# A change to a kernel

A Trainium2 kernel in raw Bass. Each change is traced through the code before it is run; then its result is given, and at the end why.

## The inputs

From the reference program:

~~~python
kernel_name = 'mk_xattn_ffn_d1_seqx_r4_236a9b'
_drawn_inputs = setup_inputs
def setup_inputs(seed: int=0):
    np.random.seed(seed)
    _w = jnp.asarray
    def _rec_inputs():
        import jax
        import jax.numpy as jnp
        _rk = jax.random.key(seed)
        x = -0.0002928 + 1 * jax.random.normal(jax.random.fold_in(_rk, 1), (2, 1024, 256), jnp.float32)
        _lenS = 1024 - jax.random.randint(jax.random.fold_in(_rk, 7), (2,), 0, max(1, 1024 // 4) + 1, jnp.int32)
        _lenS2 = 154 - jax.random.randint(jax.random.fold_in(_rk, 8), (2,), 0, max(1, 154 // 4) + 1, jnp.int32)
        _ctx_1024P = jax.random.normal(jax.random.fold_in(_rk, 11), (2, 16, 256), jnp.float32)
        _ctx_1024c = jax.random.dirichlet(jax.random.fold_in(_rk, 511), 0.3 * jnp.ones((16,), jnp.float32), (2, 154))
        _ctx_1024t = jnp.einsum('bsk,bkd->bsd', _ctx_1024c, _ctx_1024P)
        _ctx_1024t = _ctx_1024t * jax.lax.rsqrt(jnp.mean(jnp.square(_ctx_1024t)) + 1e-12) * 0.953939
        ctx_1024 = 0.000227908 + 0.99994 * (_ctx_1024t + 0.3 * jax.random.normal(jax.random.fold_in(_rk, 611), (2, 154, 256), jnp.float32))
        return (x, ctx_1024)
    x, ctx_1024 = _rec_inputs()
    def _L0_xattn_setup():
        import jax, jax.numpy as jnp
        import numpy as np
        HEADS = 16
        key = jax.random.key(seed)
        ks = jax.random.split(key, 6)
        b, n, m, dim = (2, 512, 128, 256)
        s = dim ** (-0.5)
        return {'x': jax.random.normal(ks[0], (b, n, dim), jnp.float32), 'mem': jax.random.normal(ks[1], (b, m, dim), jnp.float32), 'Wq': jax.random.normal(ks[2], (dim, dim), jnp.float32) * s, 'Wkv': jax.random.normal(ks[3], (dim, 2 * dim), jnp.float32) * s, 'Wout': jax.random.normal(ks[4], (dim, dim), jnp.float32) * s, 'bout': jnp.zeros((dim,), jnp.float32)}
    _L0_xattn_all = _L0_xattn_setup()
    _L0_xattn_in = {k: v for k, v in _L0_xattn_all.items() if k in ('Wq', 'Wkv', 'Wout', 'bout')}
    del _L0_xattn_all
    def _L0_ffn_setup():
        import jax, jax.numpy as jnp
        import numpy as np
        key = jax.random.key(seed)
        k0, k1, k2, k3 = jax.random.split(key, 4)
        B, S, D, F, E = (8, 512, 256, 512, 8)
        x = jax.random.normal(k0, (B, S, D), dtype=jnp.float32)
        Wg = jax.random.normal(k1, (D, E), dtype=jnp.float32) * 0.02
        W1 = jax.random.normal(k2, (E, D, F), dtype=jnp.float32) * 0.02
        W2 = jax.random.normal(k3, (E, F, D), dtype=jnp.float32) * 0.02
        return {'x': x, 'Wg': Wg, 'W1': W1, 'W2': W2}
    _L0_ffn_all = _L0_ffn_setup()
    _L0_ffn_in = {k: v for k, v in _L0_ffn_all.items() if k in ('Wg', 'W1', 'W2')}
    del _L0_ffn_all
    return {'x': x, 'ctx_1024': ctx_1024, 'L0_xattn_Wq': _L0_xattn_in['Wq'], 'L0_xattn_Wkv': _L0_xattn_in['Wkv'], 'L0_xattn_Wout': _L0_xattn_in['Wout'], 'L0_xattn_bout': _L0_xattn_in['bout'], 'L0_ffn_Wg': _L0_ffn_in['Wg'], 'L0_ffn_W1': _L0_ffn_in['W1'], 'L0_ffn_W2': _L0_ffn_in['W2']}
def setup_inputs(seed=0):
    import zlib
    import numpy as np
    out = dict(_drawn_inputs(seed))
    spreads = {'L0_xattn_bout': (0.0, 0.1)}
    factors = {'L0_ffn_Wg': 4.095, 'L0_ffn_W1': 3.907, 'L0_ffn_W2': 3.83}
    for name, (base, spread) in spreads.items():
        noise = np.random.default_rng([zlib.crc32(name.encode()), seed]).standard_normal(out[name].shape)
        drawn = base * np.exp(spread * noise) if base else spread * noise
        out[name] = jnp.asarray(drawn.astype(out[name].dtype))
    for name, factor in factors.items():
        out[name] = (out[name] * factor).astype(out[name].dtype)
    return out
~~~

## The kernel

This version passes the check below. Parts that the changes do not touch are left out, as marked.

~~~python
from contextlib import ExitStack
import concourse.bass as bass
from concourse import mybir
F32 = mybir.dt.float32
BF16 = mybir.dt.bfloat16
I32 = mybir.dt.int32
U32 = mybir.dt.uint32
U16 = mybir.dt.uint16
ALU = mybir.AluOpType
ACT = mybir.ActivationFunctionType
AX = mybir.AxisListType
P = 128
NB = 2
S = 1024
M = 154
D = 256
KT = D // P
H = 16
HD = D // H
NG = 4
GH = H // NG
J = M + S
JT = -(-J // P)
JP = JT * P
QT = S // P
T = NB * S
TT = T // P
E = 8
F = 512
FT = F // P
CAP = T // E
NS = (T + E * (P - 1)) // P + 1
SCALE = float(HD) ** -0.5
EPS = 1e-5
# ... lines 35 to 41 stand in the diff
XW = 2 * D
RING = 4
NST = 3
NS = -(-NS // RING) * RING
NS_MOST = (T // P + E // 2) // RING * RING
# ... lines 47 to 49 left out
VC = 32
# ... lines 51 to 56 left out
STEPS = []
# ... lines 58 to 64 left out
NSTEP = len(STEPS)
# ... lines 66 to 75 left out
def split_at_bank(c0, c1):
    out = []
    while c0 < c1:
        c = min(c1, (c0 // 512 + 1) * 512)
        out.append((c0, c))
        c0 = c
    return out
def halves(pieces):
    cut = min(range(1, len(pieces)), key=lambda i: abs(sum(p[2] - p[1] for p in pieces[:i]) - sum(p[2] - p[1] for p in pieces[i:])))
# ... lines 85 to 91 stand in the diff
            return es.enter_context(nc.sbuf_tensor(name, shape, dt))
        def sem(name):
            return es.enter_context(nc.semaphore(name))
        xres = sb("xres", [P, TT, D])
# ... lines 96 to 98 left out
        VN = NB * JT * D
        v_all = wts[:, E * KT * F + E * FT * D - VN:].rearrange("p (b t n) -> p b t n", b=NB, t=JT)
        E_EARLY = (E * FT * D - VN) // (FT * D)
        piece = w1_sb[:, 0:NPIECES * 3 * 512 // 2].bitcast(BF16).rearrange("p (a c n) -> p a c n", a=NPIECES, c=3)
        piece_f = sb("piece_f", [P, 2304])
# ... lines 104 to 106 left out
        c0 = GH * QT * 3
        mrow = piece_f[:, c0:c0 + GH * QT].rearrange("p (h q) -> p h q", h=GH)
        c0 += GH * QT
        shift = piece_f[:, c0:c0 + GH * QT].bitcast(BF16).rearrange("p (q h c) -> p q h c", q=QT, h=GH)
        c0 += GH * QT
# ... lines 112 to 118 stand in the diff
        icol = mid[:, c0:c0 + P].bitcast(I32)
        ic2 = mid[:, c0 + P:c0 + 2 * P].bitcast(I32)
        q_st = [sb(f"q_st{i}", [SROWS, GH, S], BF16) for i in range(2)]
        k_st = [sb(f"k_st{i}", [SROWS, GH, JP], BF16) for i in range(2)]
        v_st = [sb(f"v_st{i}", [P, JT, GH, VC]) for i in range(2)]
        flat_t = sb("pbuf", [P, TT * XW])
# ... lines 125 to 131 stand in the diff
        wq_sb = flat[:, c0:c0 + KT * D].rearrange("p (k n) -> p k n", k=KT)
        c0 += KT * D
# ... lines 134 to 136 left out
        wout_sb = sb("wout_sb", [P, KT, D])
        wg_sb = sb("wg_sb", [P, KT, E])
        ident = sb("ident", [P, P])
# ... lines 140 to 144 left out
        before = sb("before", [P, P], BF16)
        ones_b = sb("ones_b", [P, P], BF16)
        seen = sb("seen", [P, P])
# ... lines 148 to 151 left out
        stats = sb("stats", [P, TT, 6])
        mv = sb("mv", [P, TT, 2])
# ... lines 154 to 159 stand in the diff
        bpeak = sb("bpeak", [P, NB, KT, 2])
        zeros_b = sb("zeros_b", [P, P], BF16)
        ps = es.enter_context(nc.psum_tensor("ps", [P, 4096], F32))
        def bank(i):
            return ps[:, 512 * i:512 * i + 512]
        st_ps = [ps[:, 1024 * i:1024 * i + 1024] for i in range(NST)]
        o_ps = ps[:, 1024 * NST:1024 * NST + 1024]
# ... lines 167 to 179 left out
        w2_small = sem("w2_small")
# ... lines 181 to 186 left out
        dve_step = sem("dve_step")
# ... lines 188 to 204 left out
        rows_sent = sem("rows_sent")
        v_in = sem("v_in")
        biased = sem("biased")
        st_ready = sem("st_ready")
        exp_done = sem("exp_done")
        mask_done = sem("mask_done")
        pv_done = sem("pv_done")
# ... lines 212 to 223 stand in the diff
        xt2_ready = sem("xt2_ready")
        xt2_done = sem("xt2_done")
        lg_ready = sem("lg_ready")
# ... lines 227 to 278 left out
        def work(n):
            a = mid[:, work_at[0]:work_at[0] + n]
# ... lines 281 to 296 stand in the diff
        def rwork(i, n):
            buf, at = route[i]
# ... lines 299 to 345 left out
        ndig = sb("ndig", [P, 4])
# ... lines 347 to 357 stand in the diff
            xr = x.rearrange("b (t p) d -> p (b t) d", p=P)
            n = TT // 4
            for i in range(4):
                sp.dma_start(xres[:, i * n:(i + 1) * n, :], xr[:, i * n:(i + 1) * n, :]).then_inc(x_in[i], 16)
                if i == 1:
                    sp.dma_start(wq_sb[:, :, :], Wq.rearrange("(k p) n -> p k n", p=P)).then_inc(w_in, 16)
                    sp.dma_start(wkv_sb[:, :, :], Wkv.rearrange("(k p) n -> p k n", p=P)).then_inc(w_in, 16)
# ... lines 365 to 380 left out
            def stage(pa, b, m):
                for c in range(NPROD):
                    for st, src, part, w in ((q_st, qd, QPART, S), (k_st, kd, KPART, J)):
                        sp.dma_start(st[pa][c:KROWS:NPROD, :, 0:w],
                                     src[bass.ds(b, 1), bass.ds(m, 1), part[c], GH * HD * pa:GH * HD * (pa + 1), :]
                                     .rearrange("b m (r d) n -> d (b m r) n", d=HD)).then_inc(qk_in[pa], 16)
# ... lines 387 to 390 left out
            def first_weights(es):
                weights(es, KT * F, w1_sb, W1, w1_in, KT)
            def second_weights(es):
                weights(es, FT * D, w2_sb, W2, w2_in, FT)
# ... lines 395 to 401 left out
            for i in range(NPIECES):
                sp.wait_ge(qk_out[i], 16 * stores(i, 2 * PER_B))
            def shift_rows(pa, g0):
                sp.wait_ge(flag_done, g0 // (2 * KT) + 1)
                fl = sp.value_load(flag[0:1, bass.ds(g0 // (2 * KT), 1)], min_val=0, max_val=1)
                with sp.If(fl > 0):
# ... lines 408 to 434 stand in the diff
            fl = sp.value_load(more[0:1, 0:1], min_val=0, max_val=1)
            with sp.If(fl > 0):
                for u in range(RING):
                    sp.wait_ge(sent[u], 16 * (NS // RING))
        @blk.gpsimd
        def _(pool):
# ... lines 441 to 470 left out
            def load_v(pa, b, m):
                g = 2 * m + pa
                nc.gpsimd.tensor_copy(v_st[pa][:, :, :, 0:HD],
                                      v_all[:, bass.ds(b, 1), :, bass.ds(g * (GH * HD), GH * HD)]
                                      .rearrange("p b t (h c) -> p (b t) h c", h=GH)).then_inc(v_in, 1)
            for i in range(len(QK)):
# ... lines 477 to 484 left out
                nc.gpsimd.tensor_tensor(piece[:, i % NPIECES, 2, 0:w], rem[:, i % NREM, 0:w],
                                        piece[:, i % NPIECES, 1, 0:w], ALU.subtract).then_inc(low_done, 1)
            pool.wait_ge(bias_in, 16)
            pool.wait_ge(xn_done, TT)
# ... lines 489 to 501 stand in the diff
                pool.sem_inc(index_there, 1)
                pool.indirect_dma_start(xs_sb[u], None, rows_d[:, :], bass.IndirectOffsetOnAxis(take_ix[u][:, :], 0),
# ... lines 504 to 538 left out
        def _(act):
# ... lines 540 to 555 left out
            for jn, job in enumerate(JOBS):
# ... lines 557 to 578 left out
                if job[0] in "qk":
# ... lines 580 to 583 left out
                    if nqk == 5:
# ... lines 585 to 618 stand in the diff
            act.sem_inc(fg_done, 2)
            nc.scalar.activation(warm[:, :], rstd[0:1, 0:1], ACT.Gelu)
# ... lines 621 to 654 left out
        def _(pe):
# ... lines 656 to 671 left out
            for jn, job in enumerate(JOBS):
# ... lines 673 to 706 left out
                else:
                    m, n0, w = job[2:]
                    c0 = n0 + (M if job[0] == "q" else 0)
# ... lines 710 to 716 left out
            for jn in range(len(JOBS) - NBK, len(JOBS) - 2):
# ... lines 718 to 733 stand in the diff
                    for jn in range(len(JOBS) - 2, len(JOBS)):
                        free_bank(jn)
                    pe.wait_ge(o_free, g0 + 1)
                    pe.wait_ge(v_in, g0 + 1)
                    pe.wait_ge(exp_done, (g0 * NSTEP + s) * GH + GH + NST)
                else:
                    pe.wait_ge(mask_done, g0 * ((NSTEP - 1) * GH) + s * GH)
                for (t, a, z, dc) in pieces:
                    for r in range(GH):
                        last = nc.tensor.matmul(o_ps[32 * r:32 * r + 32, a:z], v_st[pa][:, t, r, :],
                                                pbuf[:, s % 2, r, a + dc:z + dc],
# ... lines 745 to 752 stand in the diff
                        for (c0, w) in max_pieces(qt):
                            pe.wait_ge(mx_done[pa], r * NPIECE + ((g0 // 2) * (GH * NPIECE) + i + 1))
# ... lines 755 to 758 left out
                            if c0 + w == M + P * (qt + 1):
                                last = nc.tensor.matmul(b0[:, w - P:w], ident_b[:, :], tri[:, :], start=False, stop=True,
                                                        skip_group_check=True)
# ... lines 762 to 775 left out
            def group(pa, g0, fl, before_g=None):
# ... lines 777 to 779 left out
                for s in range(NSTEP):
                    for r in range(NST):
                        scores(pa, s, r, g0)
# ... lines 783 to 843 stand in the diff
            pe.wait_ge(probs_done, 1)
            nc.tensor.transpose(bank(0)[:, 0:P], r_probs, ident[:, :]).then_inc(pt_ready, 1)
            for i in range(ROUNDS):
                pe.wait_ge(cnt_done, i + 1)
                nc.tensor.matmul(bank(1)[:, 0:3], same_e[:, :], cnt_b[:, 0:3], start=True, stop=True).then_inc(tot_ready, 1)
# ... lines 849 to 910 left out
        def _(v):
            steps = [0]
            def seq(ins):
                steps[0] += 1
                ins.then_inc(dve_step, 1)
                v.wait_ge(dve_step, steps[0])
# ... lines 917 to 921 left out
            def statistics(t, src):
                seq(nc.vector.bn_stats(stats[:, t, :], src))
                nc.vector.bn_aggr(mv[:, t, :], stats[:, t, :]).then_inc(dve_step, 1)
                steps[0] += 1
            def variances(c, done):
                v.wait_ge(dve_step, steps[0])
                nc.vector.tensor_scalar_add(ve[:, 4 * c:4 * c + 4], mv[:, 4 * c:4 * c + 4, 1], EPS).then_inc(done, 1)
# ... lines 929 to 936 left out
            def scale_rows(tiles, src, dst, done):
                for t in tiles:
                    nc.vector.tensor_scalar(dst(t), src(t), mv[:, t, 0:1], rstd[:, t:t + 1],
                                            ALU.subtract, ALU.mult).then_inc(done, 1)
            def normalise(c, rooted, src, dst, done):
                refine(c, rooted)
                scale_rows(range(4 * c, 4 * c + 4), src, dst, done)
# ... lines 944 to 1052 left out
            def take_maxima(pa, g0):
# ... lines 1054 to 1067 left out
                nc.vector.tensor_tensor(shift[:, :, :, 1].rearrange("p q h -> p h q"), mrow[:, :, :], hi,
# ... lines 1069 to 1078 stand in the diff
                            w = min(P, S - q0)
                            off = 0
                            if t == 1:
                                w, off = 2 * P - M, M - P
# ... lines 1083 to 1099 stand in the diff
            for g in range(2 * NG):
# ... lines 1101 to 1129 stand in the diff
            rs3 = r_reset.rearrange("p (e t) -> p e t", e=E)
            seq(nc.vector.memset(r_reset, 1.0))
            seq(nc.vector.memset(rs3[:, :, 0:1], 0.0))
# ... lines 1133 to 1138 stand in the diff
            seq(nc.vector.reduce_max(r_max, lg, AX.X))
            nc.vector.tensor_tensor(pr, lg, r_max[:, :, None].broadcast_to([P, TT, E]), ALU.subtract).then_inc(lsub_done, 1)
# ... lines 1141 to 1143 left out
            nc.vector.tensor_tensor(pr, pr, r_max[:, :, None].broadcast_to([P, TT, E]), ALU.mult).then_inc(probs_done, 1)
# ... lines 1145 to 1261 left out
        "L0_ffn_Wg", "L0_ffn_W1", "L0_ffn_W2"]
# ... lines 1263 to 1269 stand in the diff
    from concourse.bass_utils import run_bass_kernel_spmd as _run
    nc = _bacc.Bacc("TRN2", target_bir_lowering=False, num_devices=1)
    arrays, args = {}, []
    for name in _INS:
        a = _np.ascontiguousarray(inputs[name])
        arrays[f"in_{name}"] = a
        args.append(nc.dram_tensor(f"in_{name}", a.shape, mybir.dt.from_np(a.dtype), kind="ExternalInput").ap())
    for i, (shape, dtype) in enumerate(_OUTS):
        args.append(nc.dram_tensor(f"out_{i}", shape, mybir.dt.from_np(_np.dtype(dtype)), kind="ExternalOutput").ap())
    for name, shape, dtype in _SCRATCH:
        args.append(nc.dram_tensor(name, shape, dtype, kind="Internal").ap())
# ... lines 1281 to 1283 left out
~~~

## The check

Each version is built for the chip and then run in the instruction-level simulator with its race detector on. The run must end, and the outputs must be finite and agree with the reference within bounds. A version can fail by a data race, a semaphore race, a deadlock, NaN or inf, wrong values, a read of memory that it has not written, or a refusal by the build. The simulator fills memory that was never written with NaN and refuses most reads of bytes that still belong to an earlier tile.

## Change 1, to the kernel above

~~~diff
--- before.py
+++ after.py
@@ -35,7 +35,6 @@
 NPROD = 6
 QPART = [0, 0, 1, 1, 0, 2]
 KPART = [0, 1, 0, 1, 2, 0]
-LAG = 7
 NPIECES = 10
 NREM = 3
 NSQ = 6
@@ -85,7 +84,19 @@
     return pieces[:cut], pieces[cut:]
 VALUE_PIECES = [halves(sorted(((t, a, z, c0 - q0) for (t, q0, c0) in step for (a, z) in split_at_bank(q0, S)),
                               key=lambda p: -p[1])) for step in STEPS]
-def xattn_ffn(nc, x, ctx, Wq, Wkv, Wout, bout, Wg, W1, W2, out, rows_d, qd, kd, force_shift=False):
+LAST = NB * NG - 1
+EXTRA = {(g, s): ("rows", 4 * (g - 5) + s - 1) for g in (5, 6) for s in range(1, 5)}
+EXTRA.update({(LAST, s): ("pair", s - 1) for s in range(1, 5)})
+USES = []
+for _g in range(NB * NG):
+    for _s in range(NSTEP):
+        USES += [("score", _g, _s, _r) for _r in range(GH)]
+        if (_g, _s) in EXTRA:
+            USES.append(EXTRA[_g, _s])
+SLOT = {u: n % NST for n, u in enumerate(USES)}
+USED_BY = {u: USES[n - NST] if n >= NST else None for n, u in enumerate(USES)}
+EXTRAS = [u for u in USES if u[0] != "score"]
+def xattn_ffn(nc, x, ctx, Wq, Wkv, Wout, bout, Wg, W1, W2, out, rows_d, qd, kd, sums_d, recs_d, force_shift=False):
     es = ExitStack()
     with es:
         def sb(name, shape, dt=F32):
@@ -112,7 +123,10 @@
         shiftT = piece_f[0:2 * GH, c0:c0 + S // 2].bitcast(BF16)
         mid = sb("mid", [P, NB * NG * S])
         xcT = mid[:, 0:NB * KT * JP].rearrange("p (b k n) -> p b k n", b=NB, k=KT)
-        oT = mid[:, :].rearrange("p (b g n) -> p b g n", b=NB, g=NG)
+        pk = mid[:, 0:NB * KT * S].rearrange("p (b k n) -> p b k n", b=NB, k=KT)
+        raw = mid[:, NB * KT * S:NB * KT * S + S]
+        den = mid[:, NB * KT * S + S:NB * KT * S + 2 * S]
+        xn2a = mid[:, NB * KT * S + 2 * S:NB * KT * S + 2 * S + QT * D].rearrange("p (t n) -> p t n", t=QT)
         c0 = NB * KT * JP
         bias = mid[:, c0:c0 + D]
         c0 += D
@@ -125,7 +139,7 @@
         flat = flat_t[:, :]
         pbuf = flat[:, 0:2 * GH * S].rearrange("p (a h n) -> p a h n", a=2, h=GH)
         xn = flat[:, 0:TT * D].rearrange("p (t n) -> p t n", t=TT)
-        rows = flat[:, :].rearrange("p (t n) -> p t n", t=TT)
+        xn2b = flat[:, 0:QT * D].rearrange("p (t n) -> p t n", t=QT)
         ctx_sb = flat[:, TT * D:TT * D + NB * 2 * D].rearrange("p (b t n) -> p b t n", b=NB, t=2)
         WK0 = TT * D
         c0 = WK0 + NB * 2 * D
@@ -154,6 +168,8 @@
         ve = sb("ve", [P, TT])
         rstd = sb("rstd", [P, TT])
         nt1 = sb("nt1", [P, TT])
+        sums_t = sb("sums_t", [P, GH * S // P])
+        recs_t = sb("recs_t", [P, GH * S // P])
         n2 = sb("n2", [P, 20])
         bnd = sb("bnd", [P, 8])
         flag = sb("flag", [P, NB], I32)
@@ -212,12 +228,28 @@
         o_free = sem("o_free")
         w1_in = sem("w1_in")
         w2_in = sem("w2_in")
-        ot_ready = sem("ot_ready")
+        raw_done = sem("raw_done")
+        packed = sem("packed")
+        sums_out = sem("sums_out")
+        sums_in = sem("sums_in")
+        recs_done = sem("recs_done")
+        recs_out = sem("recs_out")
+        den_in = sem("den_in")
+        scaled = sem("scaled")
+        extra_ready = sem("extra_ready")
+        extra_done = sem("extra_done")
+        pv_upper = sem("pv_upper")
+        last_raw = sem("last_raw")
+        flip_ready = sem("flip_ready")
         on_done = sem("on_done")
-        ont_ready = sem("ont_ready")
-        ont_done = sem("ont_done")
+        back_ready = sem("back_ready")
+        back_done = sem("back_done")
         wo_ready = sem("wo_ready")
         x1_done = sem("x1_done")
+        pool_step = sem("pool_step")
+        refined = sem("refined")
+        xn2a_done = sem("xn2a_done")
+        xn2p_done = sem("xn2p_done")
         ve2_done = sem("ve2_done")
         sqrt2_done = sem("sqrt2_done")
         xn2_done = sem("xn2_done")
@@ -281,16 +313,17 @@
             work_at[0] += n
             assert work_at[0] <= NB * NG * S
             return a
-        xs_sb = [work(XW) for _ in range(RING)]
-        y_sb = [work(D) for _ in range(RING)]
+        of_tile = work(TT * NS).rearrange("p (t n) -> p t n", t=TT)
+        hv = work(TT * 2 * NS).rearrange("p (t c n) -> p t c n", t=TT, c=2)
+        in_tile = [work(P) for _ in range(RING)]
         xT_sb = [work(D) for _ in range(2)]
         hT_sb = [work(F) for _ in range(2)]
-        in_tile = [work(P) for _ in range(RING)]
-        of_tile = work(TT * NS).rearrange("p (t n) -> p t n", t=TT)
-        hv = work(TT * 2 * NS).rearrange("p (t c n) -> p t c n", t=TT, c=2)
-        on_sb = piece_f[:, 0:2 * D].rearrange("p (a n) -> p a n", a=2)
-        onT_sb = piece_f[:, 2 * D:4 * D].rearrange("p (a n) -> p a n", a=2)
-        xt2_sb = piece_f[:, 4 * D:6 * D].rearrange("p (a n) -> p a n", a=2)
+        y_sb = [work(D) for _ in range(RING)]
+        xs_sb = [work(XW) for _ in range(RING)]
+        HC = GH * HD
+        on_sb = piece_f[:, 0:2 * 5 * HC].rearrange("p (a c) -> p a c", a=2)
+        c0 = 2 * 5 * HC
+        xt2_sb = piece_f[:, c0:c0 + 4 * D].rearrange("p (a n) -> p a n", a=2)
         w1c_sb = [piece_f[:, i * KT * F:(i + 1) * KT * F] for i in range(2)]
         TE = TT * E
         route = [[v_st[i][:, :, :, :].rearrange("p t h c -> p (t h c)"), 0] for i in range(2)]
@@ -347,11 +380,9 @@
         cnt_b = sb("cnt_b", [P, 4], BF16)
         lim = sb("lim", [P, 2])
         warm = sb("warm", [1, 1])
-        rec = sb("rec", [P, 2, H])
+        rec = sb("rec", [P, 2, 4 * GH])
         tok = sb("tok", [P, TT], I32)
         slot_no = sb("slot_no", [P, NS], I32)
-        def xt2_bank(t):
-            return 0 if t + LAG >= TT + 2 and t % 2 else 6
         blk = es.enter_context(nc.Block())
         @blk.sync
         def _(sp):
@@ -408,27 +439,57 @@
                     sp.wait_ge(shT_ask[pa], g0 // 2 + 1)
                     for r in range(GH):
                         sp.dma_start(q_st[pa][KROWS:SROWS, r, :], shiftT[2 * r:2 * r + 2, :]).then_inc(sh_in[pa], 16)
+            def pack(g):
+                b, k, pa = g // NG, g % NG // 2, g % 2
+                sp.wait_ge(raw_done, g + 1)
+                sp.dma_start(sums_d[g], raw[HD:P:VC, :]).then_inc(sums_out, 16)
+                for r in range(GH):
+                    at = GH * HD * pa + HD * r
+                    sp.dma_start(pk[at:at + HD, b, k, :], raw[VC * r:VC * r + HD, :]).then_inc(packed, 16)
+            def sums_back(g):
+                sp.wait_ge(sums_out, 16 * (g + 1))
+                sp.dma_start(sums_t[:, :], sums_d[g].rearrange("r (a n) -> (r a) n", n=GH * S // P)).then_inc(sums_in, 16)
+            def spread(g):
+                pa = g % 2
+                sp.wait_ge(recs_done, g + 1)
+                sp.dma_start(recs_d[g].rearrange("r (a n) -> (r a) n", n=GH * S // P), recs_t[:, :]).then_inc(recs_out, 16)
+                sp.wait_ge(recs_out, 16 * (g + 1))
+                if g >= 2:
+                    sp.wait_ge(scaled, g - 1)
+                for r in range(GH):
+                    at = GH * HD * pa + HD * r
+                    sp.dma_start(den[at:at + HD, :], recs_d[g, r, :].partition_broadcast(HD)).then_inc(den_in, 16)
             sp.wait_ge(lo_done, len(QK))
             shift_rows(0, 0)
             first_weights(range(0, 3))
-            for it in range(NG - 1):
-                shift_rows(1, it * 2 + 1)
-                sp.wait_ge(pv_done, it * (2 * NSTEP) + NSTEP + 2)
-                stage(0, (it + 1) // 2, (it + 1) % 2)
-                if it < 2:
-                    first_weights(range(3 + 3 * it, min(6 + 3 * it, E)))
-                else:
+            for g in range(2 * NG - 1):
+                shift_rows((g + 1) % 2, g + 1)
+                sp.wait_ge(pv_done, (g + 1) * NSTEP + 2)
+                pack(g)
+                if g + 2 < 2 * NG:
+                    stage(g % 2, (g + 2) // NG, (g + 2) % NG // 2)
+                sums_back(g)
+                spread(g)
+                if g == 0:
+                    first_weights(range(3, 6))
+                elif g == 2:
+                    first_weights(range(6, E))
+                elif g == 4:
                     second_weights(range(0, E_EARLY))
-                shift_rows(0, it * 2 + 2)
-                sp.wait_ge(pv_done, it * (2 * NSTEP) + 2 * NSTEP + 2)
-                stage(1, (it + 1) // 2, (it + 1) % 2)
-            shift_rows(1, 2 * NG - 1)
-            sp.wait_ge(v_in, 2 * NG)
-            second_weights(range(E_EARLY, E))
-            for c in range(TT // 4):
-                sp.wait_ge(xn2_done, 4 * c + 4)
-                sp.dma_start(rows_d.rearrange("(t p) n -> p t n", p=P)[:, 4 * c:4 * c + 4, :],
-                             rows[:, 4 * c:4 * c + 4, :]).then_inc(rows_sent, 16)
+                elif g == 5:
+                    sp.wait_ge(v_in, 2 * NG)
+                    second_weights(range(E_EARLY, E))
+            rd = rows_d.rearrange("(t p) n -> p t n", p=P)
+            def rows_away(c, src):
+                sp.dma_start(rd[:, 4 * c:4 * c + 4, 0:D], src).then_inc(rows_sent, 16)
+                sp.dma_start(rd[:, 4 * c:4 * c + 4, D:2 * D], xres[:, 4 * c:4 * c + 4, :]).then_inc(rows_sent, 16)
+            for c in range(2):
+                sp.wait_ge(xn2a_done, 4 * c + 4)
+                rows_away(c, xn2a[:, 4 * c:4 * c + 4, :])
+            sp.wait_ge(xn2p_done, 4)
+            rows_away(3, xn2b[:, 4:8, :])
+            sp.wait_ge(xn2_done, 4)
+            rows_away(2, xn2b[:, 0:4, :])
             for u in range(RING):
                 sp.wait_ge(sent[u], 16 * (NS_MOST // RING))
             sp.wait_ge(texp_done, 2)
@@ -489,13 +550,46 @@
             for t in range(TT):
                 nc.gpsimd.tensor_tensor(xres[:, t, :], xres[:, t, :], bias, ALU.add).then_inc(biased, 1)
             pool.wait_ge(vcopy_done, len(VJ))
-            for it in range(NG - 1):
-                for pa in range(2):
-                    pool.wait_ge(pv_done, it * (2 * NSTEP) + NSTEP * (pa + 1) + 2)
-                    load_v(pa, (it + 1) // 2, (it + 1) % 2)
+            def scale(g):
+                b, k, at = g // NG, g % NG // 2, GH * HD * (g % 2)
+                pool.wait_ge(v_in, min(g + 3, 2 * NG))
+                if g >= 5:
+                    pool.wait_ge(xn2a_done, 4 * (g - 4))
+                pool.wait_ge(packed, 16 * GH * (g + 1))
+                pool.wait_ge(den_in, 16 * GH * (g + 1))
+                nc.gpsimd.tensor_tensor(pk[at:at + GH * HD, b, k, :], pk[at:at + GH * HD, b, k, :], den[at:at + GH * HD, :],
+                                        ALU.mult).then_inc(scaled, 1)
+                pool.wait_ge(scaled, g + 1)
+            steps = [0]
+            def seq(ins):
+                steps[0] += 1
+                ins.then_inc(pool_step, 1)
+                pool.wait_ge(pool_step, steps[0])
+            def newton_rows(c):
+                a, w = rstd[:, 4 * c:4 * c + 4], nt1[:, 4 * c:4 * c + 4]
+                pool.wait_ge(ve2_done, c + 1)
+                for _ in range(4):
+                    seq(nc.gpsimd.tensor_tensor(w, a, a, ALU.mult))
+                    seq(nc.gpsimd.tensor_tensor(w, w, ve[:, 4 * c:4 * c + 4], ALU.mult))
+                    seq(nc.gpsimd.tensor_scalar(w, w, -0.5, 1.5, ALU.mult, ALU.add))
+                    seq(nc.gpsimd.tensor_tensor(a, a, w, ALU.mult))
+                for t in range(4 * c, 4 * c + 4):
+                    nc.gpsimd.tensor_scalar(xn2a[:, t, :], xres[:, t, :], mv[:, t, 0:1], rstd[:, t:t + 1],
+                                            ALU.subtract, ALU.mult).then_inc(xn2a_done, 1)
+            for g in range(2 * NG - 1):
+                if g + 2 < 2 * NG:
+                    pool.wait_ge(pv_done, (g + 1) * NSTEP + 2)
+                    load_v(g % 2, (g + 2) // NG, (g + 2) % NG // 2)
+                if g >= 5:
+                    newton_rows(g - 5)
+                scale(g)
+            pool.wait_ge(refined, 1)
+            for t in range(12, 16):
+                nc.gpsimd.tensor_scalar(xn2b[:, t - QT, :], xres[:, t, :], mv[:, t, 0:1], rstd[:, t:t + 1],
+                                        ALU.subtract, ALU.mult).then_inc(xn2p_done, 1)
             pool.wait_ge(idx_done, 2)
-            pool.wait_ge(rows_sent, 16 * (TT // 4))
-            pool.wait_ge(ot_ready, TT)
+            pool.wait_ge(rows_sent, 16 * 2 * (TT // 4))
+            pool.wait_ge(lg_ready, TT)
             def take(u, k, at):
                 nc.gpsimd.tensor_tensor(take_ix[u][:, :], slot_tok[:, bass.ds(k, 1)], zero1[:, :], ALU.add).then_inc(took, 1)
                 pool.wait_ge(took, at)
@@ -585,34 +679,42 @@
                         root(3)
                         nc.scalar.activation(warm[:, :], rstd[0:1, 0:1], ACT.Exp)
             assert part_due is None
-            def exps(g0):
+            def exps(g):
                 for s in range(NSTEP):
                     c0 = STEPS[s][0][2]
                     c1 = STEPS[s][-1][2] + S - STEPS[s][-1][1]
                     for r in range(GH):
-                        act.wait_ge(st_ready, (g0 * NSTEP + s) * GH + r + 1)
+                        act.wait_ge(st_ready, (g * NSTEP + s) * GH + r + 1)
                         if r == 0:
-                            act.wait_ge(pv_done, g0 * NSTEP + s + 1)
-                        nc.scalar.activation(pbuf[:, s % 2, r, c0:c1], st_ps[(s * GH + r) % NST][:, c0:c1], ACT.Exp,
+                            act.wait_ge(pv_done, g * NSTEP + s + 1)
+                        nc.scalar.activation(pbuf[:, s % 2, r, c0:c1], st_ps[SLOT["score", g, s, r]][:, c0:c1], ACT.Exp,
                                              scale=SCALE).then_inc(exp_done, 1)
             for g in range(2 * NG):
                 exps(g)
-            for t in range(TT + LAG + 1):
-                if t >= 1 and t <= TT:
-                    act.wait_ge(ont_ready, t)
-                    if t >= 3:
-                        act.wait_ge(wo_ready, t - 2)
-                    nc.scalar.copy(onT_sb[:, (t - 1) % 2, :], bank(2 + (t - 1) % 2)[:, 0:D]).then_inc(ont_done, 1)
-                if t >= 2 and (t - 2) % 4 == 3 and t - 2 < TT:
-                    c = (t - 2) // 4
-                    act.wait_ge(ve2_done, c + 1)
-                    nc.scalar.activation(rstd[:, 4 * c:4 * c + 4], ve[:, 4 * c:4 * c + 4], ACT.Sqrt).then_inc(sqrt2_done, 1)
-                u = t - LAG
-                if 0 <= u < TT:
-                    act.wait_ge(xt2_ready, u + 1)
-                    if u >= 2:
-                        act.wait_ge(lg_ready, u - 1)
-                    nc.scalar.copy(xt2_sb[:, u % 2, :], bank(xt2_bank(u))[:, 0:D]).then_inc(xt2_done, 1)
+            nc.scalar.activation(warm[:, :], rstd[0:1, 0:1], ACT.Sqrt)
+            def take_xt2(n):
+                act.wait_ge(xt2_ready, n + 1)
+                if n >= 2:
+                    act.wait_ge(lg_ready, 2 * (n - 1))
+                nc.scalar.copy(xt2_sb[:, n % 2, :], bank(n % 2)).then_inc(xt2_done, 1)
+            def take_back(n, half):
+                act.wait_ge(back_ready, n + 1)
+                nc.scalar.copy(pk[GH * HD:P, 1, 1, 512 * half:512 * half + 512],
+                               bank(4 + half)[GH * HD:P, :]).then_inc(back_done, 1)
+            def root2(n, c):
+                act.wait_ge(ve2_done, 2 + n + 1)
+                nc.scalar.activation(rstd[:, 4 * c:4 * c + 4], ve[:, 4 * c:4 * c + 4], ACT.Sqrt).then_inc(sqrt2_done, 1)
+            take_xt2(0)
+            take_xt2(1)
+            take_back(0, 1)
+            take_back(1, 0)
+            take_xt2(2)
+            take_xt2(3)
+            root2(0, 3)
+            root2(1, 2)
+            nc.scalar.activation(warm[:, :], rstd[0:1, 0:1], ACT.Exp)
+            for n in range(4, 8):
+                take_xt2(n)
             act.wait_ge(lsub_done, 1)
             nc.scalar.activation(r_probs, r_probs, ACT.Exp).then_inc(lexp_done, 1)
             act.sem_inc(fx_done, 2)
@@ -718,16 +820,42 @@
                 free_bank(jn)
             pe.wait_ge(low_done, len(QK))
             pe.wait_ge(ones_rows, 16 * 4)
+            def buffer_for(use):
+                by = USED_BY[use]
+                if by is None:
+                    return
+                if by[0] == "score":
+                    pe.wait_ge(exp_done, (by[1] * NSTEP + by[2]) * GH + by[3] + 1 + NST)
+                else:
+                    pe.wait_ge(extra_done, EXTRAS.index(by) + 1)
             def scores(pa, s, r, g0):
-                pe.wait_ge(exp_done, (g0 * NSTEP + s) * GH + r + 1)
+                use = ("score", g0, s, r)
+                buffer_for(use)
                 for (t, q0, c0) in STEPS[s]:
                     for (a, z) in split_at_bank(c0, c0 + S - q0):
                         for c in range(0, P, 32):
-                            last = nc.tensor.matmul(st_ps[(s * GH + r) % NST][c:c + 32, a:z],
+                            last = nc.tensor.matmul(st_ps[SLOT[use]][c:c + 32, a:z],
                                                     k_st[pa][:, r, t * P + c:t * P + c + 32],
                                                     q_st[pa][:, r, q0 + a - c0:q0 + z - c0], start=True, stop=True,
                                                     skip_group_check=True)
                 last.then_inc(st_ready, 1)
+            def extra(use):
+                buffer_for(use)
+                to = st_ps[SLOT[use]]
+                if use[0] == "rows":
+                    t = use[1]
+                    pe.wait_ge(scaled, NG)
+                    pe.wait_ge(w2_small, 32)
+                    for k in range(KT):
+                        last = nc.tensor.matmul(to[:, 0:D], pk[:, 0, k, t * P:(t + 1) * P], wout_sb[:, k, :],
+                                                start=(k == 0), stop=(k == KT - 1), skip_group_check=True)
+                else:
+                    pe.wait_ge(scaled, NG + 2)
+                    for i in range(2):
+                        t = 2 * use[1] + i
+                        last = nc.tensor.matmul(to[:, i * D:(i + 1) * D], pk[:, 1, 0, t * P:(t + 1) * P], wout_sb[:, 0, :],
+                                                start=True, stop=True, skip_group_check=True)
+                last.then_inc(extra_ready, 1)
             def values(pa, s, g0, half):
                 pieces = VALUE_PIECES[s][half]
                 if s == 0:
@@ -745,8 +873,13 @@
                                                 start=(t == 0), stop=(t == STEP_TILES[-1][-1]), skip_group_check=True)
                 if half == 1:
                     last.then_inc(pv_done, 1)
+                elif g0 == LAST and s == NSTEP - 1:
+                    last.then_inc(pv_upper, 1)
             def maxima(pa, g0):
                 pe.wait_ge(exp_done, g0 * (NSTEP * GH) + NST)
+                done = len([u for u in EXTRAS if u in [EXTRA[at] for at in EXTRA if at[0] < g0]])
+                if done:
+                    pe.wait_ge(extra_done, done)
                 with pe.Fori(0, GH) as r:
                     i = 0
                     for qt in range(QT):
@@ -783,61 +916,78 @@
                     values_before(0, pa, s, g0, before_g)
                     scores(pa, s, NST, g0)
                     values_before(1, pa, s, g0, before_g)
+                    if (g0, s) in EXTRA:
+                        extra(EXTRA[g0, s])
             for g in range(2 * NG):
                 if g == 2 * KT:
                     fl = shifted(1)
                 group(g % 2, g, fl, g - 1 if g else None)
             for half in range(2):
                 values(1, NSTEP - 1, 2 * NG - 1, half)
-            pe.wait_ge(o_free, 2 * NG + 1)
-            pe.wait_ge(w2_small, 32)
-            def rows_out(t):
-                if t >= 2:
-                    pe.wait_ge(on_done, t - 1)
-                for g in range(NG):
-                    last = nc.tensor.transpose(bank(t % 2)[:, g * P:(g + 1) * P],
-                                               oT[:, t // QT, g, (t % QT) * P:(t % QT + 1) * P], ident[:, :])
-                last.then_inc(ot_ready, 1)
-            def back(t):
-                pe.wait_ge(on_done, t + 1)
-                if t >= 2:
-                    pe.wait_ge(ont_done, t - 1)
-                for k in range(KT):
-                    last = nc.tensor.transpose(bank(2 + t % 2)[:, k * P:(k + 1) * P], on_sb[:, t % 2, k * P:(k + 1) * P], ident[:, :])
-                last.then_inc(ont_ready, 1)
-            def wout(t):
-                pe.wait_ge(ont_done, t + 1)
-                if t >= 2:
-                    pe.wait_ge(x1_done, t - 1)
-                for k in range(KT):
-                    last = nc.tensor.matmul(bank(4 + t % 2)[:, 0:D], onT_sb[:, t % 2, k * P:(k + 1) * P], wout_sb[:, k, :],
-                                            start=(k == 0), stop=(k == KT - 1))
+            pe.wait_ge(exp_done, 2 * NG * NSTEP * GH + NST)
+            pe.wait_ge(extra_done, len(EXTRAS))
+            def xt2(n, tiles):
+                if n >= 2:
+                    pe.wait_ge(xt2_done, n - 1)
+                for i, t in enumerate(tiles):
+                    src = xn2a[:, t, :] if t < QT else xn2b[:, t - QT, :]
+                    for k in range(KT):
+                        last = nc.tensor.transpose(bank(n % 2)[:, (i * KT + k) * P:(i * KT + k + 1) * P],
+                                                   src[:, k * P:(k + 1) * P], ident[:, :])
+                last.then_inc(xt2_ready, 1)
+            def logits(n, tiles):
+                pe.wait_ge(xt2_done, n + 1)
+                for i, t in enumerate(tiles):
+                    for k in range(KT):
+                        last = nc.tensor.matmul(bank(7)[:, t * E:(t + 1) * E],
+                                                xt2_sb[:, n % 2, (i * KT + k) * P:(i * KT + k + 1) * P], wg_sb[:, k, :],
+                                                start=(k == 0), stop=(k == KT - 1), skip_group_check=True)
+                    last.then_inc(lg_ready, 1)
+            def flip(n, half):
+                pe.wait_ge(last_raw, n + 1)
+                for i in range(4):
+                    at = (4 * half + i) * P
+                    last = nc.tensor.transpose(bank(2 + half)[:, i * P:(i + 1) * P], raw[:, at:at + P], ident[:, :])
+                last.then_inc(flip_ready, 1)
+            def back(n, half):
+                pe.wait_ge(on_done, n + 1)
+                for i in range(4):
+                    last = nc.tensor.transpose(bank(4 + half)[:, i * P:(i + 1) * P], on_sb[:, half, i * HC:(i + 2) * HC], ident[:, :])
+                last.then_inc(back_ready, 1)
+            def wout(bk, n, tiles):
+                pe.wait_ge(back_done, n + 1)
+                for i, t in enumerate(tiles):
+                    last = nc.tensor.matmul(bk[:, i * D:(i + 1) * D], pk[:, 1, 1, (t - QT) * P:(t - QT + 1) * P], wout_sb[:, 1, :],
+                                            start=True, stop=True)
                 last.then_inc(wo_ready, 1)
-            def xt2(t):
-                pe.wait_ge(xn2_done, t + 1)
-                same = [u for u in range(t) if xt2_bank(u) == xt2_bank(t)]
-                if same:
-                    pe.wait_ge(xt2_done, same[-1] + 1)
-                for k in range(KT):
-                    last = nc.tensor.transpose(bank(xt2_bank(t))[:, k * P:(k + 1) * P], rows[:, t, k * P:(k + 1) * P], ident[:, :])
-                last.then_inc(xt2_ready, 1)
-            def logits(t):
-                pe.wait_ge(xt2_done, t + 1)
-                for k in range(KT):
-                    last = nc.tensor.matmul(bank(7)[:, t * E:(t + 1) * E], xt2_sb[:, t % 2, k * P:(k + 1) * P], wg_sb[:, k, :],
-                                            start=(k == 0), stop=(k == KT - 1))
-                last.then_inc(lg_ready, 1)
-            for t in range(TT + LAG + 1):
-                if t < TT:
-                    rows_out(t)
-                if 1 <= t <= TT:
-                    back(t - 1)
-                if 2 <= t <= TT + 1:
-                    wout(t - 2)
-                if 0 <= t - LAG < TT:
-                    xt2(t - LAG)
-                if 0 <= t - LAG - 1 < TT:
-                    logits(t - LAG - 1)
+            for n in range(2):
+                pe.wait_ge(xn2a_done, 4)
+                xt2(n, (2 * n, 2 * n + 1))
+            flip(0, 1)
+            flip(1, 0)
+            logits(0, (0, 1))
+            back(0, 1)
+            logits(1, (2, 3))
+            back(1, 0)
+            pe.wait_ge(scaled, 2 * NG - 1)
+            wout(bank(6), 0, (12, 13))
+            wout(bank(3), 0, (14, 15))
+            wout(bank(2), 1, (8, 9))
+            wout(bank(5), 1, (10, 11))
+            pe.wait_ge(xn2a_done, 8)
+            for n in range(2, 4):
+                xt2(n, (2 * n, 2 * n + 1))
+            for n in range(2, 4):
+                logits(n, (2 * n, 2 * n + 1))
+            for n, t in ((4, 12), (5, 14), (6, 8), (7, 10)):
+                if t >= 12:
+                    pe.wait_ge(xn2p_done, t - 12 + 2)
+                else:
+                    pe.wait_ge(xn2_done, t - 8 + 2)
+                xt2(n, (t, t + 1))
+                if n > 4:
+                    logits(n - 1, ((12, 13), (14, 15), (8, 9))[n - 5])
+            logits(7, (10, 11))
             def keep_running(n):
                 for _ in range(n):
                     nc.tensor.matmul(bank(4)[:, 0:P], ones_b[:, :], same_e[:, :], start=True, stop=True)
@@ -1069,10 +1219,38 @@
                                         ALU.subtract).then_inc(sh_done[pa], 1)
                 v.wait_ge(shT_ready[pa], g0 // 2 + 1)
                 nc.vector.tensor_copy(shiftT[:, :], st_ps[0][0:2 * GH, 0:512].bitcast(BF16)).then_inc(shT_ask[pa], 1)
+            def take_extra(use):
+                n = EXTRAS.index(use)
+                v.wait_ge(extra_ready, n + 1)
+                if use[0] == "pair":
+                    x2 = xres[:, QT + 2 * use[1]:QT + 2 * use[1] + 2, :].rearrange("p t n -> p (t n)")
+                    nc.vector.tensor_tensor(x2, x2, st_ps[SLOT[use]][:, 0:2 * D], ALU.add).then_inc(extra_done, 1)
+                    return
+                t = use[1]
+                nc.vector.tensor_tensor(xres[:, t, :], xres[:, t, :], st_ps[SLOT[use]][:, 0:D], ALU.add).then_inc(extra_done, 1)
+                v.wait_ge(extra_done, n + 1)
+                statistics(t, xres[:, t, :])
+                if t % 4 == 3:
+                    c = t // 4
+                    si, sf = nt1[:, 4 * c:4 * c + 4].bitcast(I32), rstd[:, 4 * c:4 * c + 4]
+                    v.wait_ge(dve_step, steps[0])
+                    seq(nc.vector.tensor_scalar_add(ve[:, 4 * c:4 * c + 4], mv[:, 4 * c:4 * c + 4, 1], EPS))
+                    seq(nc.vector.tensor_scalar(si, ve[:, 4 * c:4 * c + 4].bitcast(I32), 1, None, ALU.logical_shift_right))
+                    seq(nc.vector.tensor_copy(sf, si))
+                    seq(nc.vector.tensor_scalar(sf, sf, -1.0, float(0x5f3759df), ALU.mult, ALU.add))
+                    seq(nc.vector.tensor_copy(si, sf))
+                    nc.vector.tensor_copy(sf, si.bitcast(F32)).then_inc(ve2_done, 1)
+            def reciprocals(g):
+                v.wait_ge(sums_in, 16 * (g + 1))
+                if g:
+                    v.wait_ge(recs_out, 16 * g)
+                nc.vector.reciprocal(recs_t[:, :], sums_t[:, :]).then_inc(recs_done, 1)
             def masks(g0):
                 for s in range(1, NSTEP):
                     if g0 == 0 and s == NSTEP - 2:
                         digit_constants()
+                    if g0 > 0 and s == NSTEP - 2:
+                        reciprocals(g0 - 1)
                     for r in range(GH):
                         v.wait_ge(exp_done, (g0 * NSTEP + s) * GH + r + 1 + NST)
                         for (t, q0, c0) in STEPS[s]:
@@ -1083,17 +1261,22 @@
                             a = pbuf[:, s % 2, r, c0:c0 + w]
                             last = nc.vector.scalar_tensor_tensor(a, a, 3.0e38, seen[:, off:off + w], ALU.min, ALU.mult)
                         last.then_inc(mask_done, 1)
-            def take_outputs(pa, g0):
+                    if (g0, s) in EXTRA:
+                        take_extra(EXTRA[g0, s])
+            def take_outputs(g0):
                 v.wait_ge(biased, TT)
                 v.wait_ge(pv_done, g0 * NSTEP + NSTEP + 2)
-                nc.vector.tensor_copy(
-                    oT[:, bass.ds(g0 // (2 * KT), 1), bass.ds(g0 % (2 * KT), 1), :].rearrange("p b g n -> p (b g n)"),
-                    o_ps).then_inc(o_free, 1)
+                if g0:
+                    v.wait_ge(sums_out, 16 * g0)
+                    v.wait_ge(packed, 16 * GH * g0)
+                nc.vector.tensor_copy(raw, o_ps).then_inc(raw_done, 1)
+                v.wait_ge(raw_done, g0 + 1)
+                v.sem_inc(o_free, 1)
             def group(pa, g0, fl, before_g=None):
                 with v.If(fl > 0):
                     take_maxima(pa, g0)
                 if before_g is not None:
-                    take_outputs(1 - pa, before_g)
+                    take_outputs(before_g)
                 masks(g0)
             seq(nc.vector.memset(mx, -3.0e38))
             v.wait_ge(flag_done, 2)
@@ -1101,29 +1284,19 @@
                 if g % (2 * KT) == 0:
                     fl = v.value_load(flag[0:1, g // (2 * KT):g // (2 * KT) + 1], min_val=0, max_val=1)
                 group(g % 2, g, fl, g - 1 if g else None)
-            take_outputs(1, 2 * NG - 1)
-            def normalise_heads(t):
-                v.wait_ge(ot_ready, t + 1)
-                src = bank(t % 2).rearrange("p (g c) -> p g c", c=32)
-                if t >= 2:
-                    v.wait_ge(ont_ready, t - 1)
-                seq(nc.vector.reciprocal(rec[:, t % 2, :], src[:, :, HD]))
-                nc.vector.tensor_tensor(on_sb[:, t % 2, :].rearrange("p (h c) -> p h c", c=HD), src[:, :, 0:HD],
-                                        rec[:, t % 2, :, None].broadcast_to([P, H, HD]), ALU.mult).then_inc(on_done, 1)
-            for t in range(TT + 2):
-                if t < TT:
-                    normalise_heads(t)
-                u = t - 2
-                if u >= 0:
-                    v.wait_ge(wo_ready, u + 1)
-                    nc.vector.tensor_tensor(rows[:, u, D:2 * D], xres[:, u, :], bank(4 + u % 2)[:, 0:D], ALU.add).then_inc(x1_done, 1)
-                    v.wait_ge(x1_done, u + 1)
-                    statistics(u, rows[:, u, D:2 * D])
-                    if u % 4 == 3:
-                        variances(u // 4, ve2_done)
-                if u % 4 == 0 and u >= 4:
-                    normalise(u // 4 - 1, sqrt2_done, lambda i: rows[:, i, D:2 * D], lambda i: rows[:, i, 0:D], xn2_done)
-            normalise(TT // 4 - 1, sqrt2_done, lambda i: rows[:, i, D:2 * D], lambda i: rows[:, i, 0:D], xn2_done)
+            v.wait_ge(sums_out, 16 * LAST)
+            v.wait_ge(packed, 16 * GH * LAST)
+            v.wait_ge(pv_upper, 1)
+            nc.vector.tensor_copy(raw[:, 512:S], o_ps[:, 512:S]).then_inc(last_raw, 1)
+            v.wait_ge(pv_done, 2 * NG * NSTEP + 2)
+            nc.vector.tensor_copy(raw[:, 0:512], o_ps[:, 0:512]).then_inc(last_raw, 1)
+            seq(nc.vector.memset(on_sb[:, :, 0:HC], 0.0))
+            for n, half in enumerate((1, 0)):
+                v.wait_ge(flip_ready, n + 1)
+                src = bank(2 + half).rearrange("p (g c) -> p g c", c=VC)
+                seq(nc.vector.reciprocal(rec[:, half, :], src[:, :, HD]))
+                nc.vector.tensor_tensor(on_sb[:, half, HC:].rearrange("p (g d) -> p g d", d=HD), src[:, :, 0:HD],
+                                        rec[:, half, :, None].broadcast_to([P, 4 * GH, HD]), ALU.mult).then_inc(on_done, 1)
             seq(nc.vector.tensor_copy(tok1[:, :], tok[:, :]))
             seq(nc.vector.tensor_copy(nowhere[:, :], slot_no[:, :]))
             seq(nc.vector.memset(r_one, 1.0))
@@ -1133,6 +1306,38 @@
             seq(nc.vector.tensor_scalar(r_e8, fcol[:, 0:E], -1.0, float(E), ALU.mult, ALU.add))
             seq(nc.vector.tensor_scalar(r_i128, fcol[:, 0:16], float(P), None, ALU.mult))
             seq(nc.vector.tensor_copy(cand[:, :], digit[:, 0, :]))
+            def refine2(n, c):
+                a, w = rstd[:, 4 * c:4 * c + 4], nt1[:, 4 * c:4 * c + 4]
+                v.wait_ge(sqrt2_done, n + 1)
+                seq(nc.vector.reciprocal(a, a))
+                seq(nc.vector.tensor_tensor(w, a, a, ALU.mult))
+                seq(nc.vector.tensor_tensor(w, w, ve[:, 4 * c:4 * c + 4], ALU.mult))
+                seq(nc.vector.tensor_scalar(w, w, -0.5, 1.5, ALU.mult, ALU.add))
+                nc.vector.tensor_tensor(a, a, w, ALU.mult).then_inc(refined, 1)
+                v.wait_ge(refined, n + 1)
+            def x1_pair(n, t, bk):
+                v.wait_ge(wo_ready, n + 1)
+                x2 = xres[:, t:t + 2, :].rearrange("p t n -> p (t n)")
+                nc.vector.tensor_tensor(x2, x2, bk, ALU.add).then_inc(x1_done, 1)
+                v.wait_ge(x1_done, n + 1)
+                for u in (t, t + 1):
+                    nc.vector.bn_stats(stats[:, u, :], xres[:, u, :]).then_inc(dve_step, 1)
+                    steps[0] += 1
+            def means2(c):
+                v.wait_ge(dve_step, steps[0])
+                for t in range(4 * c, 4 * c + 4):
+                    nc.vector.bn_aggr(mv[:, t, :], stats[:, t, :]).then_inc(dve_step, 1)
+                    steps[0] += 1
+                variances(c, ve2_done)
+            x1_pair(0, 12, bank(6))
+            x1_pair(1, 14, bank(3))
+            means2(3)
+            x1_pair(2, 8, bank(2))
+            refine2(0, 3)
+            x1_pair(3, 10, bank(5))
+            means2(2)
+            refine2(1, 2)
+            scale_rows(range(8, 12), lambda t: xres[:, t, :], lambda t: xn2b[:, t - QT, :], xn2_done)
             v.wait_ge(lg_ready, TT)
             lg = bank(7)[:, 0:TE].rearrange("p (t e) -> p t e", e=E)
             pr = r_probs.rearrange("p (t e) -> p t e", e=E)
@@ -1263,7 +1468,9 @@
 _OUTS = [((NB, S, D), "float32")]
 _SCRATCH = [("token_rows", (T, XW), F32),
             ("q_cut", (NB, KT, 3, P, S), BF16),
-            ("k_cut", (NB, KT, 3, P, J), BF16)]
+            ("k_cut", (NB, KT, 3, P, J), BF16),
+            ("sums", (NB * NG, GH, S), F32),
+            ("reciprocals", (NB * NG, GH, S), F32)]
 def kernel(**inputs):
     import numpy as _np
     import concourse.bacc as _bacc
~~~

### Trace

1. The hunks, in order.
- `LAG` goes. `LAST`, `EXTRA`, `USES`, `SLOT`, `USED_BY` and `EXTRAS` arrive, and two DRAM scratch tensors are added.
- `mid` is recut: `pk`, `raw`, `den`, `xn2a` replace `oT`. `xn2b` lies over `pbuf`. `sums_t` and `recs_t` are new.
- About twenty semaphores are new.
- The `work` order changes; `on_sb` and `xt2_sb` are recut.
- SP gets `pack`, `sums_back`, `spread` and new row stores.
- Pool gets `scale` and `newton_rows`.
- ACT gets a new tail.
- PE gets `extra`, `pv_upper` and a new tail.
- DVE gets `take_extra`, `reciprocals`, a new `take_outputs` and a new tail.

2. `mid` has 8192 columns: `pk` 0–4096, `raw` 4096–5120, `den` 5120–6144, `xn2a` 6144–8192. JP is 1280, so `xcT` ends at 5120 and `bias` is 5120–5376, inside `den`. Can `den` arrive before the bias adds finish? `spread(0)` waits `recs_done`, and DVE gets there after `take_outputs(0)`, which has `v.wait_ge(biased, TT)`. This overlap closes. The printed `work` calls take 384+768+512+512+1024+1024+2048 = 6272 columns. If they start at 0, `xs_sb[3]` crosses `xn2a`, but Pool first waits `rows_sent` 128 and `lg_ready` 16, after both readers.

3. Slots. A score use n previously waited `exp_done` n+1 with a baseline of 3; `buffer_for` waits (n-3)+1+3 = n+1 when no extra lies between. A use whose slot an extra held before waits `extra_done` at that extra's position in `EXTRAS`. PE issues the extra after the step's scores, and DVE drains it after that step's masks, so neither waits on later work of the other.

4. Is there a cycle through `scaled`? Group 5's rows want `scaled` 4, thus `scale(3)`, whose `den` follows `reciprocals(3)` in `masks(4)`: earlier. Group 7's pairs want `scaled` 6, thus `scale(5)`; its reciprocals are in `masks(6)`, and `newton_rows(0)` needs `ve2_done` 1 from group 5. `v_in` 8, needed by group 7, is raised before `newton_rows(0)`. No cycle appears.

5. `raw` and its DMAs. `take_outputs(g)` waits `sums_out` 16g and `packed` 64g before overwriting `raw`, and `pack(g)` waits `raw_done` g+1. So no pack of g+1 can begin before all four of g have landed, and every threshold on `packed` is met by one set of increments. `recs_out` and `sums_in` are likewise waited on before their next use.

6. `den_in` has the same shape, so the same question applies: can `spread(g+1)` raise it before the four DMAs of `spread(g)` have landed? `spread(g)` ends with four `.then_inc(den_in, 16)` and SP goes on. For g+1 = 1 the line `if g >= 2: sp.wait_ge(scaled, g - 1)` does not apply. For g+1 = 2 it asks `scaled` 1, which proves only `scale(0)`, not the landing of `spread(1)`.

7. Does another chain close it? `spread(1)` needs `recs_done` 2, so DVE inside `masks(2)`; that needs group 2's scores and values, with `v_in` 3. Pool raises `v_in` 3 in its iteration 0, before `scale(0)`. DVE's waits there are on `sums_out`, `packed`, `sums_in` and `recs_out`. None covers `den_in`. So while Pool stands at `pool.wait_ge(den_in, 64)`, up to eight DMAs may be adding to the count. The Trainium skill, on DMA, says completion is not FIFO per issuing engine, and that two DMAs in flight on one semaphore can satisfy a wait before the first has landed. The two spreads write different partition halves, so the den bytes themselves are not overwritten; the threshold is what is ambiguous. Spreads 4 and 6 do gain order through the extras; spread 5 does not.

8. The tail on banks. `logits(0)` writes bank 7 after `flip(0, 1)`, which waits `last_raw` 1, so the DVE copy out of bank 7 is over. Bank 3 is read by DVE before `on_done`, and `wout(bank(3))` follows `back_done`. Bank 5 is drained by `take_back(0, 1)` before `wout(bank(5))`. `on_sb[:, half, i*HC:(i+2)*HC]` puts block i+1 on partitions 64–127, where `take_back` copies it. `xn2b` is written only after `refined` or `sqrt2_done`, long after the last `pbuf` read.

9. `pv_upper` rises after half 0 of the last step, and DVE then copies `o_ps[:, 512:S]`. Does half 1 touch bank 7? Widths per tile are 1024, 1024, 922, 794, 666, 538, 410, 282, 154, 26. Should the last step be tiles 5 and 6, the pieces sort as 614–1024, 512–1024, 486–512; the cut falls after the first (410 against 538), and half 1 writes 512–1024 during the copy. Should it be tiles 2 and 9, half 0 holds 998 and 512, and all is well. `STEPS` is left out, so this stays possible, not shown.

10. ACT's `warm` reads `rstd[0:1, 0:1]`, which `newton_rows(0)` writes. The last exps follow a group 7 pair that waits `scaled` 6, hence `scale(5)` and `xn2a_done` 4. Ordered.

11. The arithmetic: the shift-and-subtract seed goes through fp32, leaving a rough guess, and four Newton rounds repair it. The numbers hold.

12. Weighing: step 6 shows an unordered threshold on printed lines; step 9 is a bank conflict that depends on an unseen order, and would come only in the last group. The forecast is a semaphore race on `den_in`, first possible at the group 0 wait, with doubt as to whether the detector separates the increments of one SP queue. If it does not, the likeliest result is a pass, with `pv_upper` as its riskiest access.

Verdict before the run: it fails with a semaphore race (chance of passing: 42 in 100).

### Result

The version passed the check.

## Why change 1 passed

A near version failed with a data race:

~~~text
RaceCondition: Serialization hazard (Pool instruction with Q7 core 4 reading SBUF partitions 64-79 then Pool instruction with Q7 core 0 reading SBUF partitions 64-79): the earlier instruction is Pool instruction #86 and engine Pool is only synchronized with Pool instructions through #84 when the current instruction issues; two Q7 cores both reading, or both writing, the same 16 SBUF partitions at the same time can corrupt data and hang the Pool engine (seen on trn2 hardware). Make the Pool engine wait for the earlier instruction's completion before it issues the current one.
Earlier instruction:
[cut]
~~~

From that version to this one:

~~~diff
--- before.py
+++ after.py
@@ -553,8 +553,12 @@
             def scale(g):
                 b, k, at = g // NG, g % NG // 2, GH * HD * (g % 2)
+                pool.wait_ge(v_in, min(g + 3, 2 * NG))
+                if g >= 5:
+                    pool.wait_ge(xn2a_done, 4 * (g - 4))
                 pool.wait_ge(packed, 16 * GH * (g + 1))
                 pool.wait_ge(den_in, 16 * GH * (g + 1))
                 nc.gpsimd.tensor_tensor(pk[at:at + GH * HD, b, k, :], pk[at:at + GH * HD, b, k, :], den[at:at + GH * HD, :],
                                         ALU.mult).then_inc(scaled, 1)
+                pool.wait_ge(scaled, g + 1)
             steps = [0]
             def seq(ins):
~~~

The place most at risk is the pair of Pool instructions around an odd `scale(g)`. There `at` is 64, so Q7 core 0 handles partitions 64–79. `load_v` and the `newton_rows` writes start at partition 0, so there core 4 handles those partitions. The message gives the rule: two cores both reading, or both writing, the same 16 partitions can corrupt data and hang Pool. The Trainium skill on GPSIMD adds that consecutive Pool instructions are no barrier between cores.

`pool.wait_ge(v_in, min(g + 3, 2 * NG))` asks 4 at g = 1, the increment of the `load_v` just issued. At g = 5 it asks 8, and `pool.wait_ge(xn2a_done, 4 * (g - 4))` asks 4, covering the four normalised rows. `pool.wait_ge(scaled, g + 1)` then holds the next start-0 instruction until the multiply ends.

The near version lacked these three waits. Its message has core 4 reading, then core 0 reading, 64–79, with Pool synchronised only through #84. The pair is not named; likely it is `load_v` and `scale(1)`. `packed` and `den_in` count DMAs and do not prove that the latest `load_v` has finished. Behaviour on a chip: not run.

The trace in hindsight. No step visited Pool against Pool. Step 4 read `scaled` and `v_in` only for cycles, and step 6 quoted none of `scale`'s own waits. The odd `at` and `load_v` over all partitions were printed, and showed what those waits are for.

Steps 6 and 7 led to the wrong verdict, and step 12 repeated their unordered threshold as shown. Step 7 said no wait covers `den_in`; it named `recs_out` only among DVE's waits, and neither step weighed SP's own `sp.wait_ge(recs_out, 16 * (g + 1))` in `spread`. That wait stands before every new group of `den_in` DMAs. The Trainium skill's DMA page says a semaphore increment lands only after every earlier write from that SDMA engine. If the `recs_out` DMA uses every engine that the previous `den` DMAs used, that would order them; the order of one queue alone does not put a write after an earlier write. Step 7 gave only the warnings about completion order and about two DMAs on one semaphore, and never worked out the engine counts. The check reported no semaphore race; why it cleared this wait is not shown.

Step 9's possible bank conflict was not reported in the passing version either.

To carry over. When Pool compute instructions with different start partitions touch the same partitions, check that each waits for the completion of the one before it, reads against reads included. When one DMA semaphore serves several rounds, check whether the later increments are ordered after the wait, or after the increments that it counted, before calling its threshold ambiguous.
